# A change to a kernel

A Trainium2 kernel in raw Bass. Each change is traced through the code before it is run; then its result is given, and at the end why.

## The inputs

From the reference program:

~~~python
kernel_name = 'mk_flamingo_gated_d2_seqx_r4_8be546'
~~~

The reference program's inputs, by name, type and shape:

~~~text
x: float32 [4, 512, 256]
ctx_1024: float32 [4, 512, 256]
mask_BxS2_bf1: bool [4, 512]
g_xattn: float32 [2]
g_ffn: float32 [2]
L0_xattn_Wq: float32 [256, 256]
L0_xattn_bq: float32 [256]
L0_xattn_Wk: float32 [256, 256]
L0_xattn_bk: float32 [256]
L0_xattn_Wv: float32 [256, 256]
L0_xattn_bv: float32 [256]
L0_xattn_Wp: float32 [256, 256]
L0_xattn_bp: float32 [256]
L0_ffn_gate_w: float32 [8, 256]
L0_ffn_lb_bias: float32 [8]
L0_ffn_expert_gate_w: float32 [8, 128, 256]
L0_ffn_expert_up_w: float32 [8, 128, 256]
L0_ffn_expert_down_w: float32 [8, 256, 128]
L0_ffn_shared_gate_w: float32 [256, 256]
L0_ffn_shared_up_w: float32 [256, 256]
L0_ffn_shared_down_w: float32 [256, 256]
L1_xattn_w_sim: float32 [768]
L1_xattn_b_sim: float32 [1]
L1_xattn_W_qv: float32 [1024, 256]
L1_xattn_b_qv: float32 [256]
L1_ffn_w_gate: float32 [1024, 256]
L1_ffn_w_up: float32 [1024, 256]
L1_ffn_w_down: float32 [256, 1024]
~~~

## The kernel

This version passes the check below. Parts that the changes do not touch are left out, as marked.

~~~python
from contextlib import ExitStack
import concourse.bass as bass
from concourse import mybir
from concourse.alu_op_type import AluOpType as ALU
ACT = mybir.ActivationFunctionType
F32 = mybir.dt.float32
BF16 = mybir.dt.bfloat16
U8 = mybir.dt.uint8
U16 = mybir.dt.uint16
AX_X = mybir.AxisListType.X
ds = bass.ds
P = 128
B = 4
S = 512
D = 256
DC = D // P
QT = S // P
T = B * QT
H = 16
# ... lines 20 to 23 left out
E = 8
I = 128
SH = 2
NX = E + SH
INNER = 1024
IC = INNER // P
# ... lines 30 to 34 left out
SCALE = HD ** -0.5
# ... lines 36 to 40 left out
def wait(eng, sem, value):
    if not isinstance(value, int) or value > 0:
        eng.wait_ge(sem, value)
def carve(region, sizes):
    views, lo = [], 0
    for shape in sizes:
        size = 1
        for n in shape:
            size *= n
        v = region[:, lo:lo + size]
        lo += size
        if len(shape) == 2:
            v = v.rearrange("p (a b) -> p a b", a=shape[0])
        if len(shape) == 3:
            v = v.rearrange("p (a b c) -> p a b c", a=shape[0], b=shape[1])
        views.append(v)
    return views
def row_statistics(nc, sb, sem, per, tag, halves=False):
    st, x_sb = per["st"], per["x"]
    tmp = sb("lntmp" + tag, [P, 4, T], F32)
    mean = sb("mean" + tag, [P, T], F32)
    rstd = sb("rstd" + tag, [P, T], F32)
# ... lines 63 to 90 left out
def normalise_batch(pool, per, ffn, b):
    st, x_sb, tmp, steps = per["st"], per["x"], ffn["tmp"], ffn["steps"]
    own = slice(b * QT, (b + 1) * QT)
    ready = 5 * b
    if b == 0:
        pool.memset(ffn["power"][:, :], -0.5).then_inc(ffn["power_ready"], 1)
        pool.wait_ge(ffn["power_ready"], 1)
    pool.wait_ge(ffn["stats_done"], (b + 1) * QT)
    pool.tensor_tensor(tmp[:, 0, own], st[:, own, 1], st[:, own, 4], ALU.subtract)
    pool.tensor_tensor(tmp[:, 1, own], st[:, own, 1], st[:, own, 4], ALU.add)
    pool.tensor_tensor(tmp[:, 2, own], st[:, own, 2], st[:, own, 5], ALU.add).then_inc(steps, 1)
    pool.wait_ge(steps, ready + 1)
    pool.tensor_tensor(tmp[:, 3, own], tmp[:, 0, own], tmp[:, 0, own], ALU.mult)
    pool.tensor_scalar(tmp[:, 4, own], tmp[:, 1, own], 0.5, None, ALU.mult)
    pool.tensor_scalar(tmp[:, 5, own], tmp[:, 2, own], 1.0 / D, None, ALU.mult).then_inc(steps, 1)
    pool.wait_ge(steps, ready + 2)
    pool.tensor_scalar(tmp[:, 6, own], tmp[:, 3, own], 0.25, EPS, ALU.mult, ALU.add).then_inc(steps, 1)
    pool.wait_ge(steps, ready + 3)
    pool.tensor_tensor(tmp[:, 7, own], tmp[:, 5, own], tmp[:, 6, own], ALU.add).then_inc(steps, 1)
    pool.wait_ge(steps, ready + 4)
    pool.tensor_tensor(tmp[:, 8, own], tmp[:, 7, own], ffn["power"][:, 0:QT], ALU.pow).then_inc(steps, 1)
    pool.wait_ge(steps, ready + 5)
    for t in range(b * QT, (b + 1) * QT):
        last = pool.tensor_scalar(ffn["xn"][:, t, :], x_sb[:, t, :], tmp[:, 4, t:t + 1], tmp[:, 8, t:t + 1],
                                  ALU.subtract, ALU.mult)
    last.then_inc(ffn["normed"], 1)
def phase_load(nc, a, per):
    with ExitStack() as ctx:
        sem = lambda n: ctx.enter_context(nc.semaphore(n))
        loaded, gates = sem("loaded"), sem("gates")
# ... lines 121 to 135 left out
def phase_prepare(nc, a, per, qs, ks, va):
    x_sb, c32, c16 = per["x"], per["c32"], per["c16"]
# ... lines 138 to 142 left out
    with ExitStack() as ctx:
        sb = lambda n, s, d: ctx.enter_context(nc.sbuf_tensor(n, s, d))
        ps = lambda n, s, d: ctx.enter_context(nc.psum_tensor(n, s, d))
        sem = lambda n: ctx.enter_context(nc.semaphore(n))
# ... lines 147 to 158 left out
        mean, rstd, rstd_ready, ln_vector, ln_pool = row_statistics(nc, sb, sem, per, "A", halves=True)
        ps_st = [ps(f"ps_st{i}", [P, 8, P], BF16) for i in range(4)]
        ps_T = ps("ps_T", [P, DC, P], F32)
# ... lines 162 to 192 left out
        def _(dve):
# ... lines 194 to 206 left out
            def normalise(n, u):
                wait(dve, xT_done, n - 1)
                dve.tensor_scalar(xn[:, u, :], x_sb[:, ds(n, 1), :], mean[:, ds(n, 1)], rstd[:, ds(n, 1)],
                                  ALU.subtract, ALU.mult).then_inc(xn_ready, 1)
# ... lines 211 to 231 left out
            def transposed(n, u):
                dve.wait_ge(xT_done, n + 1)
                wait(dve, proj_done, n - 1)
                dve.tensor_copy(xnT[:, u, :, :], ps_T[:, :, :]).then_inc(xT_copied, 1)
# ... lines 236 to 370 left out
def phase_attend(nc, per, qs, ks, va):
    id16 = per["c16"][:, B_ID:B_ID + P]
    with ExitStack() as ctx:
        sb = lambda n, s, d: ctx.enter_context(nc.sbuf_tensor(n, s, d))
        ps = lambda n, s, d: ctx.enter_context(nc.psum_tensor(n, s, d))
        sem = lambda n: ctx.enter_context(nc.semaphore(n))
# ... lines 377 to 384 left out
        ps_o = ps("ps_o", [P, S], F32)
# ... lines 386 to 390 left out
        s_done, exp_done, pv_done, o_copied = sem("s_done"), sem("exp_done"), sem("pv_done"), sem("o_copied")
# ... lines 392 to 394 left out
        def _(pe):
# ... lines 396 to 400 left out
            def scores(s, kt, half):
                wait(pe, exp_done, s * 8 + kt * 2 + half - 1)
# ... lines 403 to 406 left out
            def values(s, u, kt):
                pe.wait_ge(exp_done, s * 8 + kt * 2 + 2)
                if kt == 0:
                    pe.wait_ge(v_ready, s + 1)
                    wait(pe, o_copied, s)
# ... lines 412 to 415 left out
            def maxima(s, u):
                pe.wait_ge(split_done, s + 1)
                wait(pe, m_ready, s)
# ... lines 419 to 454 left out
        def _(dve):
            def maxima(f, u):
                wait(dve, split_done, f - 1)
# ... lines 458 to 468 left out
        def _(pool):
# ... lines 470 to 475 left out
            def split(s, u):
                out = mparts[:, u, :, 0:3 * G].rearrange("p q (j i) -> p q j i", i=3)
                pool.wait_ge(max_done, 16 * (s + 1))
                wait(pool, mT_done, s - 1)
                pool.tensor_tensor(out[:, :, :, 0], mx[:, u, :, :], minus[:, :, :], ALU.mult).then_inc(split1, 1)
                pool.wait_ge(split1, s * 4 + 1)
                pool.tensor_tensor(mrest[:, 0, :, :], mx[:, u, :, :], out[:, :, :, 0], ALU.add).then_inc(split1, 1)
# ... lines 483 to 485 left out
                pool.tensor_tensor(mrest[:, 1, :, :], mrest[:, 0, :, :], out[:, :, :, 1], ALU.add).then_inc(split1, 1)
# ... lines 487 to 489 left out
            def stage_values(s, u):
                wait(pool, pv_done, QT * (s - 1))
# ... lines 492 to 502 left out
        def _(act):
            def exps(s, kt):
                for half in range(2):
                    act.wait_ge(s_done, s * 8 + kt * 2 + half + 1)
                    if half == 0:
                        wait(act, pv_done, s * QT + kt - 1)
                    act.activation(prob[:, kt % 2, 2 * half:2 * half + 2, :], ps_s[half][:, :, :], ACT.Exp,
                                   scale=SCALE).then_inc(exp_done, 1)
# ... lines 511 to 515 left out
            def sums_out(s):
                act.wait_ge(pv_done, QT * (s + 1))
                act.copy(o32[:, ds(s, 1), 0:S], ps_o[:, :]).then_inc(o_copied, 1)
# ... lines 519 to 531 left out
def phase_project(nc, a, per, qs, loads):
    x_sb, st = per["x"], per["st"]
    id32 = per["c32"][:, C_ID:C_ID + P]
    o32 = qs[:, :, :].rearrange("p h s -> p (h s)").bitcast(F32).rearrange("p (s c) -> p s c", s=STEPS)
    with ExitStack() as ctx:
        sb = lambda n, s, d: ctx.enter_context(nc.sbuf_tensor(n, s, d))
        ps = lambda n, s, d: ctx.enter_context(nc.psum_tensor(n, s, d))
        sem = lambda n: ctx.enter_context(nc.semaphore(n))
# ... lines 540 to 545 left out
        yb = sb("yb", [P, 2, D], F32)
        coef = sb("coef", [P, T], F32)
        ps_t = [ps(f"ps_t{i}", [P, QT, G, HPAD], F32) for i in range(2)]
        ps_o = [ps(f"ps_oT{i}", [P, DC, 2 * P], F32) for i in range(2)]
# ... lines 550 to 563 left out
        def _(act):
            def stage_sums(s, u):
                wait(act, t_done, s - 1)
                act.copy(stage[:, u, :], o32[:, ds(s, 1), 0:S].rearrange("p o c -> p (o c)")).then_inc(staged, 1)
            def transposed(b):
                for i in range(2):
                    act.wait_ge(oT_done, b * 2 + i + 1)
                    last = act.copy(onT[:, :, i * 2 * P:(i + 1) * 2 * P], ps_o[i][:, :, :])
                last.then_inc(oT_ready, 1)
# ... lines 573 to 587 left out
        def _(pe):
            def sums(b, g):
                s = b * NG + g
                pe.wait_ge(staged, s + 1)
                wait(pe, on_done, s - 1)
# ... lines 593 to 596 left out
            def transposes(b):
                pe.wait_ge(on_done, (b + 1) * NG)
                for qt in range(QT):
                    for c in range(DC):
                        last = pe.transpose(ps_o[qt // 2][:, c, (qt % 2) * P:(qt % 2 + 1) * P],
                                            on[:, qt, c * P:(c + 1) * P], id32)
                    if qt % 2:
                        last.then_inc(oT_done, 1)
            def project(b):
                pe.wait_ge(oT_ready, b + 1)
                for qt in range(QT):
                    wait(pe, y_used, b * 2 - 1 + qt // 2)
# ... lines 609 to 628 left out
        def _(dve):
            dve.tensor_scalar(coef[:, :], per["mask"][:, :], per["gates"][:, 0:1], None, ALU.mult)\
               .then_inc(coef_done, 1)
            def normalise(b, g):
                s = b * NG + g
                dve.wait_ge(t_done, s + 1)
                wait(dve, on_done, s - NG + 1)
                dve.reciprocal(recip[:, g, :, :], ps_t[g % 2][:, :, :, HD]).then_inc(r_done, 1)
                dve.wait_ge(r_done, s + 1)
                dve.tensor_tensor(on[:, :, g * G * HD:(g + 1) * G * HD].rearrange("p q (j d) -> p q j d", d=HD),
                                  ps_t[g % 2][:, :, :, 0:HD],
                                  recip[:, g, :, :].rearrange("p q (j o) -> p q j o", o=1)
                                  .broadcast_to([P, QT, G, HD]), ALU.mult).then_inc(on_done, 1)
            def residual(b):
                for h in range(2):
                    k = b * 2 + h
                    dve.wait_ge(y_done, k + 1)
                    for q in range(2):
                        last = dve.tensor_tensor(yb[:, q, :], ps_y[h][:, q, :], bp[:, :], ALU.add)
                    last.then_inc(y_biased, 1)
                    dve.wait_ge(y_biased, k + 1)
                    for q in range(2):
                        xs = x_sb[:, ds(b * QT + 2 * h + q, 1), :].rearrange("p o d -> p (o d)")
                        last = dve.scalar_tensor_tensor(out=xs, in0=yb[:, q, :],
                                                        scalar=coef[:, ds(b * QT + 2 * h + q, 1)],
                                                        in1=xs, op0=ALU.mult, op1=ALU.add)
                    last.then_inc(y_used, 1)
                    dve.wait_ge(y_used, k + 1)
                    for q in range(2):
                        last = dve.bn_stats(st[:, ds(b * QT + 2 * h + q, 1), :].rearrange("p o d -> p (o d)"),
                                            x_sb[:, ds(b * QT + 2 * h + q, 1), :].rearrange("p o d -> p (o d)"))
# ... lines 660 to 668 left out
def phase_route(nc, a, per, xT_all, nselT, down, down_in):
    x_sb, c32, c16 = per["x"], per["c32"], per["c16"]
# ... lines 671 to 673 left out
    with ExitStack() as ctx:
        sb = lambda n, s, d: ctx.enter_context(nc.sbuf_tensor(n, s, d))
        ps = lambda n, s, d: ctx.enter_context(nc.psum_tensor(n, s, d))
        sem = lambda n: ctx.enter_context(nc.semaphore(n))
# ... lines 678 to 687 left out
        both = sb("both", [P, 2, E, T], F32)
# ... lines 689 to 692 left out
        mean, rstd, rstd_ready, ln_vector, ln_pool = row_statistics(nc, sb, sem, per, "B")
        ps_T = [ps(f"ps_TB{i}", [P, DC, P], F32) for i in range(2)]
# ... lines 695 to 709 left out
        def _(dve):
            ln_vector(dve)
            dve.wait_ge(rstd_ready, 2)
            def normalise(n, u):
                wait(dve, xT_done, n - 1)
                dve.tensor_scalar(xn[:, u, :], x_sb[:, ds(n, 1), :], mean[:, ds(n, 1)], rstd[:, ds(n, 1)],
                                  ALU.subtract, ALU.mult).then_inc(xn_ready, 1)
            def transposed(n, u):
                dve.wait_ge(xT_done, n + 1)
                wait(dve, lg_done, n - 1)
                wait(dve, kept, n - 1)
                dve.tensor_copy(xt[:, u, :, :], ps_T[u][:, :, :]).then_inc(xt_ready, 1)
# ... lines 722 to 743 left out
            own = score[:, :, :].rearrange("p t (e o) -> p t e o", o=1).broadcast_to([P, T, E, E])
# ... lines 745 to 760 left out
            dve.tensor_reduce(sums[:, :, :], both[:, :, :, :], AX_X, ALU.add).then_inc(sums_ready, 1)
# ... lines 762 to 787 left out
        def _(pe):
            def transposes(n, u):
                pe.wait_ge(xn_ready, n + 1)
                for c in range(DC):
                    last = pe.transpose(ps_T[u][:, c, :], xn[:, u, c * P:(c + 1) * P], id32)
                last.then_inc(xT_done, 1)
# ... lines 794 to 800 left out
            with pe.Fori(0, T // 2) as half_n0:
# ... lines 802 to 816 left out
def phase_experts(nc, a, per, xT_all, nselT, up, down, w32, wjunk, wabs, up_in, w32_in):
    x_sb = per["x"]
    with ExitStack() as ctx:
        sb = lambda n, s, d: ctx.enter_context(nc.sbuf_tensor(n, s, d))
        ps = lambda n, s, d: ctx.enter_context(nc.psum_tensor(n, s, d))
        sem = lambda n: ctx.enter_context(nc.semaphore(n))
        skip = sb("skip", [P, E, P], BF16)
        sg = sb("sg", [P, 2, S], F32)
        h = sb("h", [P, 2, S], F32)
        ps_g = [ps(f"ps_g{i}", [P, S], F32) for i in range(2)]
        ps_u = [ps(f"ps_u{i}", [P, S], F32) for i in range(2)]
        ps_y = [ps(f"ps_yE{i}", [P, 2, D], F32) for i in range(2)]
# ... lines 829 to 835 left out
        def _(pe):
            def gate_up(c, e, first):
# ... lines 838 to 841 left out
                cols = ds(c * S, S)
                for i, out in ((0, ps_g[u]), (1, ps_u[u])):
                    masked = i == 0 and e < E
                    for d in range(DC):
                        last = pe.matmul(out[:, :], up[:, e, i, d, :], xT_all[:, d, cols], start=(d == 0),
                                         stop=(d == DC - 1 and not masked))
                    if masked:
                        pe.matmul(out[:, :], skip[:, e, :], nselT[:, cols], start=False, stop=True)
# ... lines 850 to 865 left out
            with pe.Fori(0, B - 1) as c:
                chunk(c, False)
            chunk(B - 1, True)
        @block.scalar
        def _(act):
# ... lines 871 to 874 left out
            with act.Fori(0, B - 1) as c:
# ... lines 876 to 878 left out
            for e in range(NX):
                silu(B - 1, e)
                if 1 <= e <= 3:
                    wait(act, abs_done, e - 1)
                    act.activation(wjunk[:, :], w32[:, e - 1, :], ACT.Abs, accum_out=wabs[:, e - 1:e])\
                       .then_inc(abs_done, 1)
        @block.vector
        def _(dve):
            def residual(c):
                dve.wait_ge(h_used, (c + 1) * NX)
                for i in range(2):
                    xs = x_sb[:, ds(c * QT + 2 * i, 2), :]
                    dve.scalar_tensor_tensor(out=xs, in0=ps_y[i][:, :, :], scalar=per["gates"][:, 2:3], in1=xs,
                                             op0=ALU.mult, op1=ALU.add).then_inc(y_used, 1)
                dve.wait_ge(y_used, 2 * c + 2)
                for i in range(QT):
                    dve.bn_stats(per["st"][:, ds(c * QT + i, 1), :].rearrange("p o d -> p (o d)"),
                                 x_sb[:, ds(c * QT + i, 1), :].rearrange("p o d -> p (o d)"))
            def hidden(c, e, edge):
                k, u = c * NX + e, e % 2
                dve.wait_ge(silu_done, k + 1)
                if not edge:
                    dve.wait_ge(h_used, k - 1)
                dve.tensor_tensor(h[:, u, :], sg[:, u, :], ps_u[u][:, :], ALU.mult).then_inc(h_ready, 1)
            for e in range(NX):
                hidden(0, e, e < 2)
            with dve.Fori(1, B) as c:
                residual(c - 1)
                for e in range(NX):
                    hidden(c, e, False)
            residual(B - 1)
def phase_coattend(nc, a, per, ffn, free, ctok, ctxT, wqv, w32, wabs, wq16, wstat, ctx_in):
    x_sb, c32 = per["x"], per["c32"]
    id32 = c32[:, C_ID:C_ID + P]
    with ExitStack() as ctx:
        sb = lambda n, s, d: ctx.enter_context(nc.sbuf_tensor(n, s, d))
        ps = lambda n, s, d: ctx.enter_context(nc.psum_tensor(n, s, d))
        sem = lambda n: ctx.enter_context(nc.semaphore(n))
        wsim = sb("wsim", [P, 2, DC], F32)
# ... lines 918 to 925 stand in the diff
        nmax = sb("nmax", [P, QT], F32)
        lsum = sb("lsum", [P, QT], F32)
        lrec = sb("lrec", [P, QT], F32)
        own = sb("own", [P, QT], F32)
        z = sb("z", [P, 3, QT], F32)
        nz = sb("nz", [P, 1], F32)
        ez = sb("ez", [P, QT], F32)
        ezs = sb("ezs", [P, 1], F32)
        rz = sb("rz", [P, 1], F32)
        hc = sb("hc", [P, DC], F32)
# ... lines 936 to 945 stand in the diff
        S_done, max_ready, exp_done = sem("S_doneC"), sem("max_readyC"), sem("exp_doneC")
        own_done, z_half, z_ready, zmax_ready, nz_ready = (sem("own_done"), sem("z_half"), sem("z_ready"),
                                                           sem("zmax_ready"), sem("nz_ready"))
        ez_ready, hc_done, hc_step, wx_ready = sem("ez_ready"), sem("hc_done"), sem("hc_step"), sem("wx_ready")
        attT_done, attT_ready, q_done, q_ready = sem("attT_done"), sem("attT_ready"), sem("q_done"), sem("q_ready")
        l_ready = sem("l_ready")
        qT_done, qT_ready, eh_ready = sem("qT_done"), sem("qT_ready"), sem("eh_ready")
        out_done, biased, out_used = sem("out_doneC"), sem("biasedC"), sem("out_usedC")
        ones_ready, wsum_done, wstat_step, quant = sem("ones_ready"), sem("wsum_done"), sem("wstat_step"), sem("quant")
        block = ctx.enter_context(nc.Block())
        @block.sync
        def _(sp):
            sp.dma_start(wsim[:, :, :], a["wsim"]).then_inc(w_in, 16)
# ... lines 959 to 970 stand in the diff
                    last.then_inc(eT_done, 1)
            def similarity(b, q):
                n = b * QT + q
                if q == 0:
                    pe.wait_ge(sT_ready, b + 1)
                if q > 1:
                    pe.wait_ge(exp_done, n - 1)
                for c in range(DC):
                    last = pe.matmul(ps_S[q % 2][:, :], sT[:, c, q * P:(q + 1) * P], ctxT[:, c, ds(b * S, S)],
                                     start=(c == 0), stop=(c == DC - 1))
                last.then_inc(S_done, 1)
            def attended(b, q):
                n = b * QT + q
                pe.wait_ge(exp_done, n + 1)
                if q:
                    pe.wait_ge(attT_ready, n)
                for k in range(QT):
                    last = pe.transpose(ps_A[:, k, :], att[:, q, k * P:(k + 1) * P], id32)
                last.then_inc(attT_done, 1)
# ... lines 990 to 1006 stand in the diff
            def pooled(b, v):
                pe.wait_ge(ez_ready, b + 1)
                pe.matmul(ps_h[:, 2:3], ones[:, :], ezs[:, :], start=True, stop=True)
                for c in range(DC):
                    for q in range(QT):
                        last = pe.matmul(ps_h[:, c:c + 1], e[:, v, q, c * P:(c + 1) * P], ez[:, q:q + 1],
                                         start=(q == 0), stop=(q == QT - 1))
                last.then_inc(hc_done, 1)
            def features(b, v, q):
                n = b * QT + q
# ... lines 1017 to 1059 stand in the diff
            dve.tensor_scalar(wstat[:, 0:3], ps_h[:, 4:7], 1.0 / (D * INNER), 1e-5, ALU.mult, ALU.max)\
# ... lines 1061 to 1137 stand in the diff
                for q in range(QT):
                    n = b * QT + q
                    act.wait_ge(max_ready, n + 1)
                    act.activation(att[:, q, :], ps_S[q % 2][:, :], ACT.Exp, bias=nmax[:, q:q + 1],
                                   accum_out=lsum[:, q:q + 1]).then_inc(exp_done, 1)
                for q in range(QT):
                    n = b * QT + q
                    act.wait_ge(attT_done, n + 1)
# ... lines 1146 to 1155 stand in the diff
            ln_pool(pool)
            def quantise_weights(i):
                pool.tensor_scalar(w32[:, i, :], w32[:, i, :], wstat[:, 3 + i:4 + i], MAGIC, ALU.mult, ALU.add)\
                    .then_inc(quant, 1)
                pool.wait_ge(quant, 3 * i + 1)
                pool.tensor_scalar(w32[:, i, :], w32[:, i, :], MAGIC + 1.0, MAGIC - 1.0, ALU.min, ALU.max)\
                    .then_inc(quant, 1)
# ... lines 1163 to 1178 stand in the diff
                    quantise_weights(b)
def phase_bitffn(nc, per, ffn, free, wq16, wstat, out):
    x_sb, c16, xn = per["x"], per["c16"], ffn["xn"]
    id16 = c16[:, B_ID:B_ID + P]
    wg, wu = (wq16[:, i, :].rearrange("p (c n) -> p c n", c=DC) for i in range(2))
    wd = wq16[:, 2, :].rearrange("p (c n) -> p c n", c=IC)
    with ExitStack() as ctx:
        sb = lambda n, s, d: ctx.enter_context(nc.sbuf_tensor(n, s, d))
        ps = lambda n, s, d: ctx.enter_context(nc.psum_tensor(n, s, d))
        sem = lambda n: ctx.enter_context(nc.semaphore(n))
        sg, t, r = carve(free, [(2, INNER), (2, INNER), (2, INNER)])
        amax = sb("amax", [P, 6, T], F32)
        gd = sb("gd", [P, 2], F32)
        xr = sb("xr", [P, 2, D], F32)
        xq = sb("xq", [P, 2, D], BF16)
        xqT = sb("xqT", [P, 2, DC, P], BF16)
        hq = sb("hqD", [P, 2, INNER], BF16)
        hqT = sb("hqTD", [P, 2, IC, P], BF16)
        hs = sb("hs", [P, 2, 4], F32)
        ys = sb("ys", [P, T], F32)
        ps_x = ps("ps_x", [P, DC, P], BF16)
        ps_g = ps("ps_gD", [P, INNER], F32)
        ps_u = ps("ps_uD", [P, INNER], F32)
        ps_h = ps("ps_hD", [P, IC, P], BF16)
        ps_y = [ps(f"ps_yD{i}", [P, D], F32) for i in range(2)]
# ... lines 1204 to 1213 left out
        def schedule(eng, step):
            for n in range(4):
                step(n, n % 2)
            with eng.Fori(2, (T - 2) // 2) as half_n0:
                for u in range(2):
                    step(2 * half_n0 + u, u)
            for n in range(T - 2, T + 3):
                step(n, n % 2)
        @block.sync
        def _(sp):
            ov = out.rearrange("b (q p) d -> p (b q) d", p=P)
            with sp.Fori(0, T) as n:
                sp.wait_ge(y_used, n + 1)
                sp.dma_start(ov[:, ds(n, 1), :], x_sb[:, ds(n, 1), :]).then_inc(stored, 16)
            sp.wait_ge(stored, 16 * T)
        @block.gpsimd
        def _(pool):
            def quantise(n, u):
                if n % QT == 0:
                    pool.wait_ge(scales_ready, n // QT + 1)
                pool.tensor_scalar(xr[:, u, :], xn[:, n, :], amax[:, SX, n:n + 1], MAGIC, ALU.mult, ALU.add)\
                    .then_inc(xr_done, 1)
                pool.wait_ge(xr_done, n + 1)
                wait(pool, xT_done, n - 1)
                pool.tensor_scalar(xq[:, u, :], xr[:, u, :], 1.0, -MAGIC, ALU.mult, ALU.add).then_inc(xq_ready, 1)
            def rounded(n, u):
                pool.wait_ge(r_ready, n + 1)
                wait(pool, hT_done, n - 1)
                pool.tensor_scalar(hq[:, u, :], r[:, u, :], 1.0, -MAGIC, ALU.mult, ALU.add).then_inc(hq_ready, 1)
            quantise(0, 0)
            quantise(1, 1)
            normalise_batch(pool, per, ffn, B - 1)
# ... lines 1246 to 1251 left out
        def _(dve):
            def scales(b):
                own = slice(b * QT, (b + 1) * QT)
                dve.wait_ge(ffn["normed"], b + 1)
                dve.tensor_reduce(amax[:, ABS, own], xn[:, own, :], AX_X, ALU.max, apply_absolute_value=True)\
                   .then_inc(scale_step, 1)
                dve.wait_ge(scale_step, 3 * b + 1)
                dve.tensor_scalar(amax[:, AMAX, own], amax[:, ABS, own], 1e-5, None, ALU.max).then_inc(scale_step, 1)
                dve.wait_ge(scale_step, 3 * b + 2)
                dve.reciprocal(amax[:, INV, own], amax[:, AMAX, own])
                dve.tensor_scalar(amax[:, AG, own], amax[:, AMAX, own], wstat[:, 0:1], 1.0 / 127.0, ALU.mult, ALU.mult)
                dve.tensor_scalar(amax[:, AU, own], amax[:, AMAX, own], wstat[:, 1:2], 1.0 / 127.0, ALU.mult, ALU.mult)\
                   .then_inc(scale_step, 1)
                dve.wait_ge(scale_step, 3 * b + 3)
                dve.tensor_scalar(amax[:, SX, own], amax[:, INV, own], 127.0, None, ALU.mult).then_inc(scales_ready, 1)
            def transposed(n, u):
                dve.wait_ge(xT_done, n + 1)
                wait(dve, up_done, n - 1)
                dve.tensor_copy(xqT[:, u, :, :], ps_x[:, :, :]).then_inc(xT_ready, 1)
            def hidden(n, u):
                dve.wait_ge(up_done, n + 1)
                dve.wait_ge(silu_done, n + 1)
                wait(dve, r_ready, n - 1)
                dve.tensor_tensor(t[:, u, :], sg[:, u, :], ps_u[:, :], ALU.mult).then_inc(t_ready, 1)
                dve.wait_ge(t_ready, n + 1)
                dve.tensor_reduce(hs[:, u, 0:1], t[:, u, :], AX_X, ALU.max, apply_absolute_value=True)\
# ... lines 1278 to 1282 left out
                dve.reciprocal(hs[:, u, 2:3], hs[:, u, 1:2]).then_inc(hstep, 1)
# ... lines 1284 to 1287 left out
            def residual(n, u):
                dve.wait_ge(y_done, n + 1)
                xs = x_sb[:, ds(n, 1), :].rearrange("p o d -> p (o d)")
                dve.scalar_tensor_tensor(out=xs, in0=ps_y[u][:, :], scalar=ys[:, ds(n, 1)], in1=xs,
                                         op0=ALU.mult, op1=ALU.add).then_inc(y_used, 1)
            def step(n, u):
# ... lines 1294 to 1297 left out
                if live(n - 3):
                    residual(n - 3, 1 - u)
                if isinstance(n, int) and 0 <= n < B - 1:
                    scales(n + 1)
            dve.tensor_scalar(gd[:, 0:1], wstat[:, 2:3], per["gates"][:, 3:4], 1.0 / 127.0, ALU.mult, ALU.mult)
# ... lines 1303 to 1306 left out
        def _(act):
            def silu(n, u):
                act.wait_ge(gate_done, n + 1)
                wait(act, t_ready, n - 1)
                act.activation(sg[:, u, :], ps_g[:, :], ACT.Silu, scale=amax[:, AG, ds(n, 1)]).then_inc(silu_done, 1)
            def rounding(n, u):
                act.wait_ge(f_ready, n + 1)
                wait(act, hq_ready, n - 1)
                act.activation(r[:, u, :], t[:, u, :], ACT.Copy, scale=hs[:, u, 3:4], bias=MAGIC).then_inc(r_ready, 1)
            def transposed(n, u):
                act.wait_ge(hT_done, n + 1)
                wait(act, y_done, n - 1)
                act.copy(hqT[:, u, :, :], ps_h[:, :, :]).then_inc(hT_ready, 1)
# ... lines 1320 to 1328 left out
        def _(pe):
            def x_transposes(n, u):
                pe.wait_ge(xq_ready, n + 1)
                wait(pe, xT_ready, n)
# ... lines 1333 to 1335 left out
            def gate_up(n, u):
                pe.wait_ge(xT_ready, n + 1)
                for out_, w, used, done in ((ps_g, wg, silu_done, gate_done), (ps_u, wu, t_ready, up_done)):
                    wait(pe, used, n)
                    for half in range(2):
                        cols = slice(half * 512, half * 512 + 512)
# ... lines 1342 to 1345 left out
            def h_transposes(n, u):
                pe.wait_ge(hq_ready, n + 1)
                wait(pe, hT_ready, n)
# ... lines 1349 to 1351 left out
            def down(n, u):
                pe.wait_ge(hT_ready, n + 1)
                wait(pe, y_used, n - 1)
# ... lines 1355 to 1368 left out
def build(nc, a, out, stop=99):
    outer = ExitStack()
    with outer:
        sb = lambda n, s, d: outer.enter_context(nc.sbuf_tensor(n, s, d))
        per = {
            "x": sb("x", [P, T, D], F32), "st": sb("st", [P, T, 6], F32),
            "c32": sb("c32", [P, C32], F32), "c16": sb("c16", [P, C16], BF16),
            "mask_u8": sb("mask_u8", [P, T], U8), "mask": sb("mask", [P, T], F32),
            "gates_raw": sb("gates_raw", [P, 4], F32), "gates": sb("gates", [P, 4], F32),
        }
# ... lines 1379 to 1381 left out
        arrived = {n: outer.enter_context(nc.semaphore("arrived_" + n)) for n in ("experts", "context", "weights")}
# ... lines 1383 to 1389 left out
        ctok, ctxT, wqv, w32 = (late[:, lo:hi] for lo, hi in zip(cuts, cuts[1:]))
        ctok = ctok.rearrange("p (t d) -> p t d", d=D)
        ctxT = ctxT.rearrange("p (c n) -> p c n", c=DC)
        wqv = wqv.rearrange("p (k c d) -> p k c d", k=4, c=DC)
# ... lines 1394 to 1412 left out
        if stop > 2:
            with ExitStack() as ctx:
# ... lines 1415 to 1417 left out
                free = qs[:, :, :].rearrange("p h s -> p (h s)").bitcast(F32)
                ffn = {"xn": free[:, B * H * S // 2 - T * D:].rearrange("p (t d) -> p t d", d=D),
                       "tmp": sbc("ffn_tmp", [P, 9, T], F32), "power": sbc("ffn_power", [P, QT], F32)}
                ffn.update({n: ctx.enter_context(nc.semaphore("ffn_" + n))
# ... lines 1422 to 1425 left out
        if stop <= 3:
            with ExitStack() as ctx:
                st = ctx.enter_context(nc.semaphore("st"))
                block = ctx.enter_context(nc.Block())
                @block.sync
                def _(sp):
                    sp.dma_start(out.rearrange("b (q p) d -> p (b q) d", p=P), per["x"][:, :, :]).then_inc(st, 16)
                    sp.wait_ge(st, 16)
# ... lines 1434 to 1501 left out
~~~

## The check

Each version is built for the chip and then run in the instruction-level simulator with its race detector on. The run must end, and the outputs must be finite and agree with the reference within bounds. A version can fail by a data race, a semaphore race, a deadlock, NaN or inf, wrong values, a read of memory that it has not written, or a refusal by the build. The simulator fills memory that was never written with NaN and refuses most reads of bytes that still belong to an earlier tile. The race detector takes semaphore waits and drains, with what follows from them, as order. Queue order serves between TensorE's matmuls and transposes, except in the row-tile case below; on another engine it does not order a compute instruction's write after an earlier compute instruction's read, whatever the distance. It also counts as data races, when nothing orders them, two engines on one PSUM bank and 32-partition quadrant, reads included; two matmuls from different row tiles of one tiling mode into one bank and quadrant; and two Pool instructions in which different Q7 cores both read or both write the same 16 partitions, the cores being counted from each operand's start partition. A wait on an engine's compute instruction covers its earlier compute instructions. Most reads of SBUF or PSUM bytes last written under another tensor's name are refused, padding included.

## Change 1, to the kernel above

~~~diff
--- before.py
+++ after.py
@@ -918,8 +918,9 @@
         w1 = sb("w1", [P, D], F32)
         bsim = sb("bsim", [P, 1], F32)
         bqv = sb("bqv", [P, D], F32)
-        e, eT, sT, hqT, ehT, junk, att, attT = carve(free, [(2, QT, D), (2, DC, S), (DC, S), (DC, S), (DC, S),
-                                                            (QT, D), (QT, S), (2, QT, P)])
+        e, eT, sT, junk, att, attT = carve(free, [(2, QT, D), (2, DC, S), (DC, S), (QT, D), (QT, S), (2, QT, P)])
+        hqT = sb("hqT", [P, 2, DC, S], F32)
+        ehT = sb("ehT", [P, 2, DC, S], F32)
         hq = sb("hq", [P, 2, D], F32)
         wx = sb("wx", [P, DC, D], F32)
         yb = sb("ybC", [P, 2, D], F32)
@@ -936,10 +937,11 @@
         ones = sb("onesC", [P, P], F32)
         mean, rstd, rstd_ready, ln_vector, ln_pool = row_statistics(nc, sb, sem, per, "C")
         ps_T = [ps(f"ps_TC{i}", [P, DC, 2 * P], F32) for i in range(2)]
+        ps_o = ps("ps_oC", [P, 2, D], F32)
         ps_S = [ps(f"ps_SC{i}", [P, S], F32) for i in range(2)]
         ps_A = ps("ps_A", [P, QT, P], F32)
-        ps_q = ps("ps_q", [P, D], F32)
-        ps_qT = ps("ps_qT", [P, DC, P], F32)
+        ps_qqT = ps("ps_qqT", [P, 2, D], F32)
+        ps_q, ps_qT = ps_qqT[:, 0, :], ps_qqT[:, 1, :].rearrange("p (c t) -> p c t", c=DC)
         ps_h = ps("ps_h", [P, 8], F32)
         w_in = sem("w_inC")
         e_ready, eT_done, eT_ready, sT_ready = sem("e_readyC"), sem("eT_done"), sem("eT_ready"), sem("sT_ready")
@@ -959,12 +961,18 @@
             sp.dma_start(w1[:, :], a["w1"].to_broadcast([P, D])).then_inc(w_in, 16)
             sp.dma_start(bsim[:, :], a["bsim"].to_broadcast([P, 1])).then_inc(w_in, 16)
             sp.dma_start(bqv[:, :], a["bqv"].to_broadcast([P, D])).then_inc(w_in, 16)
+        def schedule(eng, batch):
+            batch(0, 0, False, False)
+            with eng.Fori(0, (B - 2) // 2) as pair:
+                for v in range(2):
+                    batch(2 * pair + v + 1, (v + 1) % 2, True, False)
+            batch(B - 1, (B - 1) % 2, True, True)
         @block.tensor
         def _(pe):
             def transposes(b, v):
                 for i in range(2):
+                    pe.wait_ge(e_ready, b * QT + 2 * i + 2)
                     for q in range(2):
-                        pe.wait_ge(e_ready, b * QT + 2 * i + q + 1)
                         for c in range(DC):
                             last = pe.transpose(ps_T[i][:, c, q * P:(q + 1) * P],
                                                 e[:, v, 2 * i + q, c * P:(c + 1) * P], id32)
@@ -990,17 +998,15 @@
             def context(b, q):
                 n = b * QT + q
                 pe.wait_ge(attT_ready, n + 1)
-                if q:
-                    pe.wait_ge(q_ready, n)
+                wait(pe, q_ready, n)
                 for k in range(QT):
-                    last = pe.matmul(ps_q[:, :], attT[:, q % 2, k, :], ctok[:, ds(b * QT + k, 1), :],
+                    last = pe.matmul(ps_q, attT[:, q % 2, k, :], ctok[:, ds(b * QT + k, 1), :],
                                      start=(k == 0), stop=(k == QT - 1))
                 last.then_inc(q_done, 1)
             def context_transposes(b, q):
                 n = b * QT + q
                 pe.wait_ge(q_ready, n + 1)
-                if q:
-                    pe.wait_ge(qT_ready, n)
+                wait(pe, qT_ready, n)
                 for c in range(DC):
                     last = pe.transpose(ps_qT[:, c, :], hq[:, q % 2, c * P:(c + 1) * P], id32)
                 last.then_inc(qT_done, 1)
@@ -1017,43 +1023,139 @@
                 if q == 0:
                     pe.wait_ge(wx_ready, b + 1)
                 pe.wait_ge(eh_ready, n + 1)
-                if q > 1:
-                    pe.wait_ge(out_used, n - 1)
+                wait(pe, out_used, n - 1)
                 cols = slice(q * P, (q + 1) * P)
                 terms = [(eT[:, v, c, cols], wx[:, c, :]) for c in range(DC)]
-                terms += [(hqT[:, c, cols], wqv[:, 1, c, :]) for c in range(DC)]
-                terms += [(ehT[:, c, cols], wqv[:, 2, c, :]) for c in range(DC)]
+                terms += [(hqT[:, v, c, cols], wqv[:, 1, c, :]) for c in range(DC)]
+                terms += [(ehT[:, v, c, cols], wqv[:, 2, c, :]) for c in range(DC)]
                 for i, (l, r) in enumerate(terms):
-                    last = pe.matmul(ps_T[q % 2][:, 0, :], l, r, start=(i == 0), stop=(i == len(terms) - 1))
+                    last = pe.matmul(ps_o[:, q % 2, :], l, r, start=(i == 0), stop=(i == len(terms) - 1))
                 last.then_inc(out_done, 1)
+            def batch(b, v, before, last):
+                feature = lambda q: features(b - 1, 1 - v, q) if before else None
+                transposes(b, v)
+                feature(0)
+                for q in range(QT):
+                    similarity(b, q)
+                attended(b, 0)
+                feature(1)
+                attended(b, 1)
+                context(b, 0)
+                attended(b, 2)
+                context(b, 1)
+                context_transposes(b, 0)
+                attended(b, 3)
+                context(b, 2)
+                context_transposes(b, 1)
+                feature(2)
+                context(b, 3)
+                context_transposes(b, 2)
+                feature(3)
+                pooled(b, v)
+                context_transposes(b, 3)
             pe.wait_ge(w_in, 16 * 4)
             pe.wait_ge(ctx_in, 16 * 3)
             pe.wait_ge(ones_ready, 1)
             pe.matmul(ps_h[:, 4:7], ones[:, :], wabs[:, :], start=True, stop=True).then_inc(wsum_done, 1)
             pe.wait_ge(wstat_step, 1)
-            with pe.Fori(0, B // 2) as half_b0:
-                b0 = 2 * half_b0
-                for v in range(2):
-                    b = b0 + v
-                    transposes(b, v)
-                    for q in range(QT):
-                        similarity(b, q)
-                    for q in range(QT):
-                        attended(b, q)
-                        if q:
-                            context(b, q - 1)
-                        if q > 1:
-                            context_transposes(b, q - 2)
-                    context(b, QT - 1)
-                    context_transposes(b, QT - 2)
-                    pooled(b, v)
-                    context_transposes(b, QT - 1)
-                    for q in range(QT):
-                        features(b, v, q)
+            schedule(pe, batch)
+            for q in range(QT):
+                features(B - 1, (B - 1) % 2, q)
         @block.vector
         def _(dve):
+            def normalise(b, v):
+                for q in range(QT):
+                    n = b * QT + q
+                    dve.tensor_scalar(e[:, v, q, :], x_sb[:, ds(n, 1), :].rearrange("p o d -> p (o d)"),
+                                      mean[:, ds(n, 1)], rstd[:, ds(n, 1)], ALU.subtract, ALU.mult)\
+                       .then_inc(e_ready, 1)
+            def transposed(b, v):
+                for i in range(2):
+                    dve.wait_ge(eT_done, b * 2 + i + 1)
+                    dve.tensor_copy(eT[:, v, :, i * 2 * P:(i + 1) * 2 * P], ps_T[i][:, :, :]).then_inc(eT_ready, 1)
+                dve.wait_ge(eT_ready, 2 * b + 2)
+                for c in range(DC):
+                    last = dve.tensor_scalar(sT[:, c, :], eT[:, v, c, :], wsim[:, 1, c:c + 1],
+                                             wsim[:, 0, c:c + 1], ALU.mult, ALU.add)
+                last.then_inc(sT_ready, 1)
+            def maximum(b, q):
+                dve.wait_ge(S_done, b * QT + q + 1)
+                dve.tensor_reduce(nmax[:, q:q + 1], ps_S[q % 2][:, :], AX_X, ALU.max, negate=True)\
+                   .then_inc(max_ready, 1)
+            def own_part(b, v):
+                for q in range(QT):
+                    last = dve.tensor_tensor_reduce(out=junk[:, q, :], in0=e[:, v, q, :], in1=w1[:, :], scale=1.0,
+                                                    scalar=0.0, op0=ALU.mult, op1=ALU.add,
+                                                    accum_out=own[:, q:q + 1])
+                last.then_inc(own_done, 1)
+            def sim_maxima(b):
+                dve.wait_ge(max_ready, (b + 1) * QT)
+                dve.wait_ge(own_done, b + 1)
+                dve.tensor_tensor(z[:, 0, :], own[:, :], nmax[:, :], ALU.subtract).then_inc(z_half, 1)
+                dve.wait_ge(z_half, b + 1)
+                dve.tensor_scalar(z[:, 1, :], z[:, 0, :], bsim[:, 0:1], None, ALU.add).then_inc(z_ready, 1)
+            def sum_inverses(b):
+                dve.wait_ge(exp_done, (b + 1) * QT)
+                dve.reciprocal(lrec[:, :], lsum[:, :]).then_inc(l_ready, 1)
+                dve.wait_ge(l_ready, b + 1)
+            def batch_maximum(b):
+                dve.wait_ge(zmax_ready, b + 1)
+                dve.tensor_reduce(nz[:, :], z[:, 2, :], AX_X, ALU.max, negate=True).then_inc(nz_ready, 1)
+            def context(b, q):
+                dve.wait_ge(q_done, b * QT + q + 1)
+                dve.tensor_scalar(hq[:, q % 2, :], ps_q, lrec[:, q:q + 1], None, ALU.mult).then_inc(q_ready, 1)
+            def context_transposed(b, v, q):
+                dve.wait_ge(qT_done, b * QT + q + 1)
+                dve.tensor_copy(hqT[:, v, :, q * P:(q + 1) * P], ps_qT).then_inc(qT_ready, 1)
+            def pooled_weights(b):
+                dve.wait_ge(hc_done, b + 1)
+                dve.reciprocal(rz[:, :], ps_h[:, 2:3]).then_inc(hc_step, 1)
+                dve.wait_ge(hc_step, b * 2 + 1)
+                dve.tensor_scalar(hc[:, :], ps_h[:, 0:2], rz[:, 0:1], None, ALU.mult).then_inc(hc_step, 1)
+                dve.wait_ge(hc_step, b * 2 + 2)
+                for c in range(DC):
+                    last = dve.scalar_tensor_tensor(out=wx[:, c, :], in0=wqv[:, 3, c, :], scalar=hc[:, c:c + 1],
+                                                    in1=wqv[:, 0, c, :], op0=ALU.mult, op1=ALU.add)
+                last.then_inc(wx_ready, 1)
+            def residual(b, q):
+                n = b * QT + q
+                dve.wait_ge(out_done, n + 1)
+                dve.tensor_tensor(yb[:, q % 2, :], ps_o[:, q % 2, :], bqv[:, :], ALU.add).then_inc(biased, 1)
+                dve.wait_ge(biased, n + 1)
+                xs = x_sb[:, ds(n, 1), :].rearrange("p o d -> p (o d)")
+                dve.scalar_tensor_tensor(out=xs, in0=yb[:, q % 2, :], scalar=per["gates"][:, 1:2], in1=xs,
+                                         op0=ALU.mult, op1=ALU.add).then_inc(out_used, 1)
+                dve.wait_ge(out_used, n + 1)
+                dve.bn_stats(per["st"][:, ds(n, 1), :].rearrange("p o d -> p (o d)"), xs)\
+                   .then_inc(ffn["stats_done"], 1)
+            def batch(b, v, before, last):
+                updated = lambda q: residual(b - 1, q) if before else None
+                transposed(b, v)
+                own_part(b, v)
+                maximum(b, 0)
+                updated(0)
+                for q in range(1, QT):
+                    maximum(b, q)
+                sim_maxima(b)
+                sum_inverses(b)
+                if not last:
+                    normalise(b + 1, 1 - v)
+                updated(1)
+                context(b, 0)
+                context(b, 1)
+                batch_maximum(b)
+                context_transposed(b, v, 0)
+                context(b, 2)
+                context_transposed(b, v, 1)
+                updated(2)
+                context(b, 3)
+                context_transposed(b, v, 2)
+                updated(3)
+                pooled_weights(b)
+                context_transposed(b, v, 3)
             ln_vector(dve)
             dve.wait_ge(rstd_ready, 2)
+            normalise(0, 0)
             dve.wait_ge(w_in, 16 * 4)
             dve.wait_ge(ctx_in, 16 * 3)
             dve.wait_ge(wsum_done, 1)
@@ -1061,77 +1163,9 @@
                .then_inc(wstat_step, 1)
             dve.wait_ge(wstat_step, 1)
             dve.reciprocal(wstat[:, 3:6], wstat[:, 0:3]).then_inc(wstat_step, 1)
-            with dve.Fori(0, B // 2) as half_b0:
-                b0 = 2 * half_b0
-                for v in range(2):
-                    b = b0 + v
-                    for q in range(QT):
-                        n = b * QT + q
-                        dve.tensor_scalar(e[:, v, q, :], x_sb[:, ds(n, 1), :].rearrange("p o d -> p (o d)"),
-                                          mean[:, ds(n, 1)], rstd[:, ds(n, 1)], ALU.subtract, ALU.mult)\
-                           .then_inc(e_ready, 1)
-                    for i in range(2):
-                        dve.wait_ge(eT_done, b * 2 + i + 1)
-                        last = dve.tensor_copy(eT[:, v, :, i * 2 * P:(i + 1) * 2 * P], ps_T[i][:, :, :])
-                    last.then_inc(eT_ready, 1)
-                    dve.wait_ge(eT_ready, b + 1)
-                    for c in range(DC):
-                        last = dve.tensor_scalar(sT[:, c, :], eT[:, v, c, :], wsim[:, 1, c:c + 1],
-                                                 wsim[:, 0, c:c + 1], ALU.mult, ALU.add)
-                    last.then_inc(sT_ready, 1)
-                    for q in range(QT):
-                        last = dve.tensor_tensor_reduce(out=junk[:, q, :], in0=e[:, v, q, :], in1=w1[:, :], scale=1.0,
-                                                        scalar=0.0, op0=ALU.mult, op1=ALU.add,
-                                                        accum_out=own[:, q:q + 1])
-                    last.then_inc(own_done, 1)
-                    for q in range(QT):
-                        dve.wait_ge(S_done, b * QT + q + 1)
-                        dve.tensor_reduce(nmax[:, q:q + 1], ps_S[q % 2][:, :], AX_X, ALU.max, negate=True)\
-                           .then_inc(max_ready, 1)
-                    dve.wait_ge(max_ready, (b + 1) * QT)
-                    dve.wait_ge(own_done, b + 1)
-                    dve.tensor_tensor(z[:, 0, :], own[:, :], nmax[:, :], ALU.subtract).then_inc(z_half, 1)
-                    dve.wait_ge(z_half, b + 1)
-                    dve.tensor_scalar(z[:, 1, :], z[:, 0, :], bsim[:, 0:1], None, ALU.add).then_inc(z_ready, 1)
-                    dve.wait_ge(exp_done, (b + 1) * QT)
-                    dve.reciprocal(lrec[:, :], lsum[:, :]).then_inc(l_ready, 1)
-                    dve.wait_ge(l_ready, b + 1)
-                    dve.wait_ge(zmax_ready, b + 1)
-                    dve.tensor_reduce(nz[:, :], z[:, 2, :], AX_X, ALU.max, negate=True).then_inc(nz_ready, 1)
-                    def context(q):
-                        n = b * QT + q
-                        dve.wait_ge(q_done, n + 1)
-                        dve.tensor_scalar(hq[:, q % 2, :], ps_q[:, :], lrec[:, q:q + 1], None, ALU.mult)\
-                           .then_inc(q_ready, 1)
-                    def context_transposed(q):
-                        n = b * QT + q
-                        dve.wait_ge(qT_done, n + 1)
-                        dve.tensor_copy(hqT[:, :, q * P:(q + 1) * P], ps_qT[:, :, :]).then_inc(qT_ready, 1)
-                    for q in range(QT):
-                        context(q)
-                        if q:
-                            context_transposed(q - 1)
-                    dve.wait_ge(hc_done, b + 1)
-                    dve.reciprocal(rz[:, :], ps_h[:, 2:3]).then_inc(hc_step, 1)
-                    dve.wait_ge(hc_step, b * 2 + 1)
-                    dve.tensor_scalar(hc[:, :], ps_h[:, 0:2], rz[:, 0:1], None, ALU.mult).then_inc(hc_step, 1)
-                    dve.wait_ge(hc_step, b * 2 + 2)
-                    for c in range(DC):
-                        last = dve.scalar_tensor_tensor(out=wx[:, c, :], in0=wqv[:, 3, c, :], scalar=hc[:, c:c + 1],
-                                                        in1=wqv[:, 0, c, :], op0=ALU.mult, op1=ALU.add)
-                    last.then_inc(wx_ready, 1)
-                    context_transposed(QT - 1)
-                    for q in range(QT):
-                        n = b * QT + q
-                        dve.wait_ge(out_done, n + 1)
-                        dve.tensor_tensor(yb[:, q % 2, :], ps_T[q % 2][:, 0, :], bqv[:, :], ALU.add).then_inc(biased, 1)
-                        dve.wait_ge(biased, n + 1)
-                        xs = x_sb[:, ds(n, 1), :].rearrange("p o d -> p (o d)")
-                        dve.scalar_tensor_tensor(out=xs, in0=yb[:, q % 2, :], scalar=per["gates"][:, 1:2], in1=xs,
-                                                 op0=ALU.mult, op1=ALU.add).then_inc(out_used, 1)
-                        dve.wait_ge(out_used, n + 1)
-                        dve.bn_stats(per["st"][:, ds(n, 1), :].rearrange("p o d -> p (o d)"), xs)\
-                           .then_inc(ffn["stats_done"], 1)
+            schedule(dve, batch)
+            for q in range(QT):
+                residual(B - 1, q)
         @block.scalar
         def _(act):
             with act.Fori(0, B) as b:
@@ -1146,10 +1180,9 @@
                     if q > 1:
                         act.wait_ge(q_done, n - 1)
                     act.copy(attT[:, q % 2, :, :], ps_A[:, :, :]).then_inc(attT_ready, 1)
-                    if q == 0:
-                        act.wait_ge(nz_ready, b + 1)
-                        act.activation(ez[:, :], z[:, 1, :], ACT.Exp, bias=nz[:, 0:1], accum_out=ezs[:, 0:1])\
-                           .then_inc(ez_ready, 1)
+                act.wait_ge(nz_ready, b + 1)
+                act.activation(ez[:, :], z[:, 1, :], ACT.Exp, bias=nz[:, 0:1], accum_out=ezs[:, 0:1])\
+                   .then_inc(ez_ready, 1)
         @block.gpsimd
         def _(pool):
             pool.memset(ones[:, :], 1.0).then_inc(ones_ready, 1)
@@ -1163,16 +1196,16 @@
                 pool.wait_ge(quant, 3 * i + 2)
                 pool.tensor_scalar(wq16[:, i, :], w32[:, i, :], 1.0, -MAGIC, ALU.mult, ALU.add).then_inc(quant, 1)
             for b in range(B):
-                if b:
-                    normalise_batch(pool, per, ffn, b - 1)
                 pool.wait_ge(z_ready, b + 1)
                 pool.partition_all_reduce(z[:, 2, :], z[:, 1, :], P, bass.bass_isa.ReduceOp.max)\
                     .then_inc(zmax_ready, 1)
                 for q in range(QT):
                     pool.wait_ge(qT_ready, b * QT + q + 1)
                     cols = slice(q * P, (q + 1) * P)
-                    pool.tensor_tensor(ehT[:, :, cols], eT[:, b % 2, :, cols], hqT[:, :, cols], ALU.mult)\
-                        .then_inc(eh_ready, 1)
+                    pool.tensor_tensor(ehT[:, b % 2, :, cols], eT[:, b % 2, :, cols], hqT[:, b % 2, :, cols],
+                                       ALU.mult).then_inc(eh_ready, 1)
+                if b:
+                    normalise_batch(pool, per, ffn, b - 1)
                 if b == 0:
                     pool.wait_ge(wstat_step, 2)
                 if b < 3:
~~~

### Trace

1. The hunks, in order.
 - Carve: `hqT` and `ehT` leave `free` and become own SBUF tensors `[P, 2, DC, S]` F32.
 - PSUM: `ps_o` `[P, 2, D]` is new. `ps_q` and `ps_qT` become the two halves of one tensor, `ps_qqT`.
 - `schedule` is new: batch 0, a Fori over pairs, then batch B-1.
 - PE `transposes` waits for `e_ready` once per pair.
 - PE `context` and `context_transposes` use `wait(...)` also at q == 0.
 - PE `features` writes `ps_o[:, q % 2, :]`, reads `hqT`/`ehT` by slot v, and is interleaved with the next batch.
 - DVE is rewritten as functions with the same interleaving; `eT_ready` now counts two per batch.
 - ACT: the `ez` activation moves behind all four `attT` copies.
 - Pool: `ehT` goes by `b % 2`; `normalise_batch` moves behind the four products.

2. SBUF space and bounds. The carve is now 2048 + 2048 + 1024 + 1024 + 2048 + 1024 = 9216 floats. `free` has B*H*S/2 = 16384 and `ffn["xn"]` takes the last 4096, so 12288 remain. The carve stays below them. `hqT` and `ehT` add 2 * 2 * 512 * 4 = 8192 bytes each, 16 KiB in all. The full total cannot be formed, since the lines for `late` and the constants are left out.

3. PSUM space. `ps_T` takes 2 banks of 2048 bytes, `ps_o` 2 * 256 * 4 = 2048 (one bank), `ps_S` two, `ps_A` one, `ps_qqT` 2048 (one), `ps_h` one. That makes eight of eight banks. It fits, but `ps_q`/`ps_qT` and the two halves of `ps_o` now each share one bank across all 128 partitions.

4. Transposes. `pe.wait_ge(e_ready, b * QT + 2 * i + 2)` gives 2 and 4 at b = 0, and 6 and 8 at b = 1. DVE increments `e_ready` once per q, 4 per batch, so the values are met. Does PE overwrite `ps_T` before DVE has copied the last batch? `normalise(b + 1, 1 - v)` follows `transposed(b, v)` on DVE, which waited for `eT_ready` of both copies, so `e_ready` covers it.

5. `eT_ready`: two increments per batch, and DVE waits for `2 * b + 2`: 2, 4, 6, 8. Consistent. PE reads `eT` in features behind `wx_ready`, whose increment comes later on DVE than that wait.

6. Is there a deadlock in batch b = 1? PE runs transposes(1), feature(0) with `wx_ready` 1 and `eh_ready` 1, both from batch 0 work, then similarity 0..3. `similarity(1, 2)` needs `exp_done` 5 and `similarity(1, 3)` needs 6. DVE gives maximum(1, 0), then residual(0, 0), which needs `out_done` 1, already issued. Then maxima 1..3 follow. ACT runs its exps and copies. `attT` q = 3 needs `q_done` of context(1, 1), which needs only `attT_ready` 6 and `q_ready` 5. `ez` follows with `nz_ready`, which Pool serves from `z_ready`. `pooled(1)` waits for `ez_ready` 2 and is reached. Pool's `normalise_batch(0)` needs `stats_done` 4, given by residual(0, 3) in DVE batch 1. No cycle appears.

7. Does `z` or `ezs` get overwritten too soon? DVE waits for `hc_done` b+1 before the next batch, and PE raises it only after `ez_ready`, so `z` is free. `ez` and `ezs` are rewritten by ACT after `nz_ready` of the next batch, later on DVE than that wait. Slots of `hqT` and `ehT` are reused two batches on, after residual(b, 3) has waited for `out_done`, so they are free too.

8. The shared bank of `ps_qqT`. PE runs `context(b, 1)`, then directly `context_transposes(b, 0)`. At b = 0:
 - `context(0, 1)`: waits `attT_ready` 2 and `q_ready` 1, writes `ps_q`, brings `q_done` to 2.
 - `context_transposes(0, 0)`: waits `q_ready` 1 (already met) and `wait(pe, qT_ready, 0)`, which emits nothing. It writes `ps_qT`.
 - DVE `context(0, 1)`: waits `q_done` 2, then reads `ps_q` and brings `q_ready` to 2.
 Does anything hold the PE transpose until that read ends? That would take `q_ready` 2, and PE first asks for 2 at `context(0, 2)` or `context_transposes(0, 1)`, both later. DVE's read waits for the context matmuls only, not for `qT_done`. So the read of bank half 0 and the transpose write of half 1 are unordered.

9. Rule. The Trainium skill's PSUM page says that a TensorE write and a VectorE read on one bank and 32-partition quadrant collide even at disjoint columns, and that the hardware does not arbitrate. The check counts the pair as a data race. The operands span all partitions, so every quadrant is shared. The old `ps_q` and `ps_qT` were separate tensors.

10. `ps_o`. Is feature(1) ordered after residual(b-1, 0)? `similarity(b, 3)` waits for `exp_done` 4b + 2, which needs maximum(b, 1), issued on DVE behind the `out_used` wait of `updated(0)`. That pair closes. Feature(2) after residual 1: `context(b, 1)` waits for `q_ready` 4b + 1, issued behind `updated(1)`; it closes too.

11. Feature(3) against residual 2. At b = 1 feature(3) has n = 3 and waits for `out_used` 2, which residual(0, 1) gives. The PE waits before it ask for `q_ready` 7 (DVE `context(b, 2)`) and `qT_ready` 6 (`context_transposed(b, 1)`), both ahead of `updated(2)` on DVE. So `ps_o[:, 1, :]` is written while DVE may read `ps_o[:, 0, :]` in the same bank. The tail is plainer still: features(3, 1) has n = 13 and waits for `out_used` 12, while residual(3, 0) reads the bank and gives 13. A second bank conflict, met later.

12. Values. The `ps_q` accumulation group is finished before the transpose into the other half starts, and the features groups run whole in TensorE order. The clearing of `has_written` by a start flag therefore does not damage an open group.

13. Forecast. No refusal or deadlock is shown by the printed lines; only the hidden SBUF total remains open. Ranked first is the unordered pair in batch 0: PE `context_transposes(0, 0)` against DVE `context(0, 1)` on the `ps_qqT` bank, with no separating wait on any schedule. The `ps_o` pairs follow from batch 1 on. The expected failure is a data race by PSUM bank conflict.

Verdict before the run: it fails with a data race (chance of passing: 4 in 100).

### Result

The version failed with a data race.

~~~text
PsumBankConflict: PSUM bank conflict (core 0): DVE READ(ps_qqT) and the earlier PE WRITE(ps_qqT) both use PSUM bank 6, partitions 0-31, and nothing orders them: the earlier instruction is PE instruction #2072 and engine DVE is only synchronized with PE instructions through #2070.
Prior Instruction I-3802 :  PE Matmult out=[dt.float32@ps_qqT_set+384:[[512, 128], [1, 128]]] in=[dt.float32@c32_set:[[320, 128], [1, 128]], dt.float32@hq_set+128:[[512, 128], [1, 128]]] start_tensor_calc=True stop_tensor_calc=True is_transpose=True tile_size=(128, 128) tile_position=(0, 0)  update:S[qT_done]++1
Current Instruction I-4319 : DVE TensorScalarPtr wait:S[q_done]>=2 out=[dt.float32@hq_set+256:[[512, 128], [1, 256]]] in=[dt.float32@ps_qqT_set:[[512, 128], [1, 256]], dt.float32@lrec_set+1:[[4, 128], [1, 1]]] op0=AluOpType.mult reverse0=False op1=AluOpType.bypass reverse1=False apply_transpose=False is_tensor_scalar_addr=False is_scalar_tensor_tensor=False is_tensor_tensor_scan=False negate_second_output=False  update:S[q_ready]++1
~~~

## Trying a fix

Step 8 found this: I-3802 is a transpose of `context_transposes(0, 0)`, PE #2072, and I-4319, with `q_done` >= 2, is DVE `context(0, 1)` on bank 6. Both directions of `ps_qqT` need ordering; step 11's `ps_o` slip needs `out_used` at n.

~~~diff
--- before.py
+++ after.py
@@ -1000,4 +1000,5 @@
                 pe.wait_ge(attT_ready, n + 1)
                 wait(pe, q_ready, n)
+                wait(pe, qT_ready, n - 1)
                 for k in range(QT):
                     last = pe.matmul(ps_q, attT[:, q % 2, k, :], ctok[:, ds(b * QT + k, 1), :],
@@ -1006,5 +1007,5 @@
             def context_transposes(b, q):
                 n = b * QT + q
-                pe.wait_ge(q_ready, n + 1)
+                pe.wait_ge(q_ready, b * QT + min(q + 2, QT))
                 wait(pe, qT_ready, n)
                 for c in range(DC):
@@ -1024,5 +1025,5 @@
                     pe.wait_ge(wx_ready, b + 1)
                 pe.wait_ge(eh_ready, n + 1)
-                wait(pe, out_used, n - 1)
+                wait(pe, out_used, n)
                 cols = slice(q * P, (q + 1) * P)
                 terms = [(eT[:, v, c, cols], wx[:, c, :]) for c in range(DC)]
~~~

Each `ps_qqT` write now follows the DVE read of the preceding one: transposes wait for the next context's read, contexts for the transposed copy two back, and `sT_ready` covers batch starts. `out_used` at n does the same for `ps_o`. Every awaited DVE step stands before the one fed by the waiting PE step, so no cycle appears. No space is added; left-out lines and a hidden later race remain the risk. Chance of passing: 88 in 100.

The patched version passed the check.

The patched version passed, so the run bears out the three waits together; neither the `out_used` hunk nor either `ps_qqT` hunk was tested alone, and it was not run on a chip. The patch cures the fault: both shared banks stay, and each PE write now waits for the last DVE read of its bank. It gives up the overlap between a write to one half and a read of the other.

## Why change 1 failed

The rule is the one in the Trainium skill's PSUM page: order between engines is owed per bank and 32-partition quadrant, not per column. Before the change, `ps_q` and `ps_qT` were separate tensors in separate banks, and the outputs alternated between the two `ps_T` tensors, so `out_used` at n - 1 was enough. Where the accesses overlap on a chip, the page reports error 1004 and wrong read data, without arbitration.

The trace in hindsight. Steps 8 and 9 decided it: the message names the pair that step 8 had found. Step 3's eight banks also fit bank 6 in declaration order. The build was passed, so the hidden SBUF total left open in steps 2 and 13 did not stop this version. Step 6 is inexact at one link: Pool raises `zmax_ready` from `z_ready`, and it is DVE `batch_maximum` that then raises `nz_ready`; its finding of no cycle does not change.

Step 11's second fault recounts correctly: `features(0, 0, 3)` in batch 1 waits for `out_used` 2, while `residual(0, 2)` gives 3; in the tail, n = 13 waits for 12. No run showed it separately. The patched version keeps `ps_o` and closes the gap by waiting for `out_used` 3 and 13 there.

To carry over. When PSUM tensors are merged into one 2 KiB bank to free space, check each access to one part against every access that another engine makes to the other part in the same 32-partition quadrant, reads against reads included: a wait that protects its own part need not order the neighbour.
